# A change to a kernel

A Trainium2 kernel in raw Bass for eight cores. Each change is traced through the code before it is run; then its result is given, and at the end why.

## The inputs

From the reference program:

~~~python
kernel_name = 'mk_seq_postln_d2_jaxref_1024_09e852'
~~~

The reference program's inputs, by name, type and shape, before any split over the cores:

~~~text
L0_attn_x: float32 [8, 2048, 1024]
L0_attn_wq: float32 [1024, 256]
L0_attn_bq: float32 [256]
L0_attn_wqc: float32 [256, 896]
L0_attn_bqc: float32 [896]
L0_attn_wqr: float32 [1024, 128]
L0_attn_bqr: float32 [128]
L0_attn_wkv: float32 [1024, 256]
L0_attn_bkv: float32 [256]
L0_attn_wkr: float32 [1024, 128]
L0_attn_bkr: float32 [128]
L0_attn_wkc: float32 [256, 896]
L0_attn_bkc: float32 [896]
L0_attn_wv: float32 [256, 1024]
L0_attn_bv: float32 [1024]
L0_attn_wo: float32 [1024, 1024]
L0_attn_bo: float32 [1024]
L0_ffn_Wg: float32 [1024, 32]
L0_ffn_W1: float32 [32, 1024, 512]
L0_ffn_W2: float32 [32, 512, 1024]
L0_ffn_W3: float32 [32, 1024, 512]
L0_ffn_Ws1: float32 [1024, 1024]
L0_ffn_Ws2: float32 [1024, 1024]
L0_ffn_Ws3: float32 [1024, 1024]
L1_attn_wq: float32 [64, 1024]
L1_attn_wk: float32 [64, 1024]
L1_attn_wv: float32 [64, 1024]
L1_attn_wo: float32 [1024, 64]
L1_ffn_w_gate: int32 [3072, 1024]
L1_ffn_w_up: int32 [3072, 1024]
L1_ffn_w_down: int32 [1024, 3072]
~~~

## The kernel

This version passes the check below. Parts that the changes do not touch are left out, as marked.

~~~python
import math
import numpy as np
import ml_dtypes
import concourse.bass as bass
import concourse.mybir as mybir
from concourse.bass import IndirectOffsetOnAxis
from concourse.bass_utils import run_bass_kernel_spmd
F32 = mybir.dt.float32
BF16 = mybir.dt.bfloat16
I32 = mybir.dt.int32
U32 = mybir.dt.uint32
U8 = mybir.dt.uint8
# ... lines 13 to 15 left out
S = 2048
# ... lines 17 to 27 left out
for _c, _dd in UNITS:
    FIRST.append(FIRST[-1] + 4 * (_c + 1))
NSTEP = FIRST[-1]
STEP = []
for _u, (_c, _dd) in enumerate(UNITS):
    for _kb in range(4 * (_c + 1)):
        STEP.append((_u, _c, _dd, _kb))
MASKED = [0]
for _u, _c, _dd, _kb in STEP:
    MASKED.append(MASKED[-1] + (_kb >= 4 * _c))
# ... lines 38 to 40 left out
for _p in range(NSTEP // 2):
    SUMMED.append(SUMMED[-1] + (_p not in PAIR_LAST))
# ... lines 43 to 46 left out
AFTER = {q: p for p, q in enumerate(BEFORE) if q is not None}
# ... lines 48 to 51 left out
HSLOT = {u: i % 2 for i, u in enumerate(SWI)}
BANK = {"b0": 0, "b1": 1, "b2": 2, "b3": 3, "b4": 4, "b5": 5, "f6": 6, "f7": 7,
# ... lines 54 to 61 left out
def loads(p):
    if source(p)[0] in ("sh", "direct"):
        return [("wd", p, i) for i in range(6)]
    return [("wl", p)]
# ... lines 66 to 73 left out
def outproj_items(tt):
    out = []
    for hf in range(2):
        out += [([("op", tt, hf, i)], i == 3) for i in range(4)]
        out[-1][0].append(("oe", tt, hf))
# ... lines 79 to 84 left out
def norm_one(c):
# ... lines 86 to 88 left out
    for i in range(3):
        op[tc][i][0].append(("L1", ta, i))
        rt[ta][2 * i][0].append(("L1", tc, i))
    op[tc][5][0].append(("L2", ta))
    op[tc][6][0].append(("L3", ta))
    op[td][2][0].append(("L2", tb))
    op[td][4][0].append(("L3", tb))
    for late, tt in ((tb, tc), (tc, td)):
        rt[late][4][0].append(("L2", tt))
        rt[late][5][0].append(("L3", tt))
    if c:
        op[tb][0][0].insert(0, ("R2", c - 1))
        op[tb][4][0].insert(0, ("R3", c - 1))
        op[tb][6][0].append(("pl", 8 * c - 8))
        op[tb][7][0].append(("pl", 8 * c - 7))
        op[tb] = op[tb][:4] + [([("RX", c - 1), ("pf", c - 1)], True)] + op[tb][4:] + slot_table(c - 1)
    out = op[ta] + op[tb] + op[tc] + op[td] + rt[ta] + rt[tb] + rt[tc] + rt[td]
    if c == 2:
        out += [([("R2", c)], True), ([], True), ([], True), ([("RX", c), ("pf", c)], True), ([], True)]
        out += [([("R3", c)], True), ([], True), ([("pl", 8 * c), ("pl", 8 * c + 1)], True)] + slot_table(c)
    return out
def slot_table(c):
    out = [([("hot", 8 * c + i)] + ([("pl", 8 * c + i + 2)] if i < 6 else []), False) for i in range(7)]
    return out + [([("hot", 8 * c + 7), ("tb", c)], True)]
PACE = 0.9
def attention_steps(seq):
# ... lines 115 to 135 stand in the diff
    for c in range(NCH):
        e = FIRST[8 * c + 8]
        put(e + 2, ("SE", c), ("EV", 8 * c + 7))
        if c < 3:
            for i in range(4):
                put(e + 3 + (i if c else i // 2), ("RQ", c, i))
            put(e + (7 if c else 5), ("HL", c))
    queue, held, spread, credit = [], False, [], 0.0
    for g in range(NSTEP + 3):
        if g < NSTEP:
            seq.append(("S", g))
        if g >= 3:
            seq.append(("X", g - 3))
            if g % 2 == 0:
                seq.append(("SM", (g - 4) // 2))
        seq += fixed.get(g, [])
        for c in range(3):
            if g == FIRST[8 * c + 8] + (10 if c else 8):
                spread = [("BC", c, dd) for dd in range(8)]
        credit = min(credit + PACE, 2.0)
        if spread and not held:
            it = spread.pop(0)
            seq += [it, ("NO",) + it[1:]]
            if not spread:
                queue += norm_one(it[1])
        elif queue and (credit >= 1.0 or spread):
# ... lines 162 to 167 left out
def tail_steps(seq):
    def flat(slots):
        return [it for items, closed in slots for it in items]
    def gu(c, m):
        return [("gu", SH0, c, m)]
    def up(c, m):
        return [("up", SH0, c, m)]
    def dn(c, m):
        return [("dn", SH0, c, 2 * m), ("dn", SH0, c, 2 * m + 1)]
    def rows(tt):
        return [("tp", tt, 0, 0), ("tp", tt, 0, 1), ("te", tt, 0), ("tp", tt, 1, 0), ("tp", tt, 1, 1), ("te", tt, 1),
                ("xt", tt)]
    def logits(tt):
        return [("rt", tt, 0), ("rt", tt, 1), ("rl", tt)]
    def fold(tt):
        return [("rm", tt), ("re", tt)]
    seq += [("lt", c) for c in range(3)]
    seq += [("RQ", 3, i) for i in range(4)] + [("HL", 3)] + gu(0, 0) + gu(0, 1)
    for dd in range(8):
        seq += [("BC", 3, dd), ("NO", 3, dd)]
        if dd % 2:
            seq += [("ly3", 12 + dd // 2)]
        if dd == 4:
            seq += up(0, 0)
    seq += up(0, 1) + gu(0, 2) + [("cast", 14)] + loads(1)
# ... lines 193 to 199 stand in the diff
    seq += [("R2", 3)] + gu(2, 0) + [("RX", 3), ("pf", 3)] + up(2, 0) + gu(2, 1) + [("R3", 3)]
    seq += [("pl", 24), ("pl", 25)] + up(2, 1) + gu(2, 2)
    for j in range(24, 32):
        seq += [("hot", j)] + ([("pl", j + 2)] if j < 30 else [])
        if j == 25:
            seq += up(2, 2) + gu(2, 3)
        if j == 27:
            seq += up(2, 3) + dn(1, 1)
        if j == 29:
            seq += dn(1, 2) + dn(1, 3)
# ... lines 210 to 216 stand in the diff
def expert_steps(seq):
    late = loads(AFTER[0])
    for e in range(EXP):
        for m in range(4):
            seq.append(("eg", e, m))
            if e and m < 3:
                seq += [("ed", e - 1, 2 * m), ("ed", e - 1, 2 * m + 1), ("sc", 3 * (e - 1) + m)]
            if e + 1 < EXP and m < 3:
                b = 3 * (e + 1) + m
                seq.append(("tr", b))
                if b + NXG < NBLK:
                    seq.append(("gt", b + NXG))
            if e and m == 2:
                late += loads(AFTER[e]) if e in AFTER and AFTER[e] < FF0 else []
                if e == 27:
                    seq += [("lx2", c) for c in range(3)]
            take = 1 + m % 2
            seq += late[:take]
            late = late[take:]
    return late
def combine_steps(seq, late):
    for c in range(NCH):
        for m in range(4):
            seq.append(("gu", SH1, c, m))
            if c == 0:
# ... lines 242 to 245 left out
            else:
# ... lines 247 to 249 left out
                if (c, m) == (1, 1):
                    seq += late + loads(AFTER[31])
                if (c, m) == (2, 0):
                    seq += loads(AFTER[32])
    for tt in range(12, 16):
        combine_tile(seq, tt)
    seq += loads(AFTER[SH1])
    seq += [("Q", 0), ("M2b", 15), ("t2", 14), ("kv", 13), ("kv", 14), ("t2", 15), ("Q", 1), ("My", 15),
            ("kv", 15), ("en",), ("Q", 2), ("LM", 0), ("LM", 1), ("Q", 3)]
def combine_tile(seq, tt):
    for hf in range(2):
        seq.append(("dc", tt, hf))
    if tt + NYR < 16:
        seq.append(("yl", tt + NYR))
    seq.append(("M2a", tt))
    if tt >= 1:
        seq.append(("M2b", tt - 1))
    if tt >= 2:
        seq.append(("t2", tt - 2))
    if tt >= 3:
        seq.append(("kv", tt - 3))
def last_steps(seq):
# ... lines 272 to 275 left out
    for tt in range(4):
# ... lines 277 to 280 left out
    for i, (p, c) in enumerate(FFN_UNITS):
        for m in range(4):
            seq.append(("gu", p, c, m))
            tt = 4 * c + 4 + m
            if p == FF0 and c < 3:
                if m >= 2:
                    seq.append(("t3", tt - 2))
                seq += out(tt)
                if m:
                    seq.append(("N2b", tt - 1))
            if p == FF0 + 1 and c < 3:
                seq += [[("N2b", 4 * c + 7), ("t3", 4 * c + 6)], [("t3", 4 * c + 7)], [], []][m]
            if i:
                q, b = FFN_UNITS[i - 1]
                seq += [("dn", q, b, 2 * m), ("dn", q, b, 2 * m + 1)]
                if q == NPASS - 1:
                    seq.append(("Za", 4 * b + m))
                    if 4 * b + m:
                        seq.append(("Zb", 4 * b + m - 1))
                if m == 3 and b == 3 and q in AFTER:
                    seq += loads(AFTER[q])
    for t in range(4):
        seq += [("dn", NPASS - 1, 3, 2 * t), ("dn", NPASS - 1, 3, 2 * t + 1), ("Za", 12 + t), ("Zb", 11 + t)]
    seq.append(("Zb", 15))
def build_sequence():
    seq = []
    for c in range(NCH):
        seq += [("A", c, m) for m in (4, 5)] + [("RP", c, nm) for nm in "qk"] \
            + [("A", c, m) for m in range(4)] + [("G7", c)] + ([("B", c - 2)] if c >= 2 else [])
        if c + 2 < NCH:
# ... lines 311 to 325 stand in the diff
    combine_steps(seq, late)
    last_steps(seq)
    return seq
SEQ = build_sequence()
class SelfSem:
    def __init__(self, eng, handle):
        self.eng = eng
        self.handle = handle
        self.n = 0
    def mark(self, instr):
        self.n += 1
        return instr.then_inc(self.handle, 1)
    def wait(self):
        self.eng.wait_ge(self.handle, self.n)
class Kern:
    def __init__(self):
        nc = bass.Bass("TRN2", target_bir_lowering=False, dynamic_dma_scratch_size=8192)
        self.nc = nc
        self.sems = {}
        self.filled = {}
        self.taken = {}
        self.done = {}
        d = {}
        def din(name, shape, dt=F32):
            d[name] = nc.dram_tensor(name, shape, dt, kind="ExternalInput").ap()
        def dmid(name, shape, dt):
# ... lines 352 to 374 left out
        def sb(name, shape, dt):
            return nc.alloc_sbuf_tensor(name, shape, dt).ap()
        self.psum = nc.alloc_psum_tensor("psum", [128, 4096], F32).ap()
        self.bA = sb("bA_s", [128, 6], F32)
        self.bqc = sb("bqc_s", [128, 7], F32)
        self.bkc = sb("bkc_s", [128, 7], F32)
        self.tri = sb("tri_s", [128, 128], BF16)
        self.upper = sb("upper_s", [128, 128], BF16)
        self.identb = sb("identb_s", [128, 128], BF16)
        self.identf = sb("identf_s", [128, 128], F32)
        self.normsel = sb("normsel_s", [128, 64], BF16)
        self.sumsel = sb("sumsel_s", [128, 60], BF16)
        self.pairsel = sb("pairsel_s", [128, 64], BF16)
        self.diagsel = sb("diagsel_s", [128, 8], F32)
        self.iota = sb("iota_s", [128, 128], F32)
        self.number = sb("number_s", [128, 64], F32)
        self.wg = sb("wg_s", [128, 256], F32)
        self.foldsel = sb("foldsel_s", [128, 32], F32)
        self.negmb = sb("negmb", [128, 32], F32)
        self.nr = sb("nr", [128, 8], F32)
        self.diag = sb("diag", [128, 8], F32)
        self.mhalf = sb("mhalf", [128, 1], F32)
        self.st = sb("st", [128, 4 * 24], F32)
        self.lgc = sb("lgc", [128, 128], F32)
        self.m8 = sb("m8", [128, 32], F32)
        self.ix8 = sb("ix8", [128, 32], U32)
        self.ixf = sb("ixf", [128, 16], F32)
        self.t4 = sb("t4", [128, 16], F32)
        self.se = sb("se", [128, 4], F32)
        self.pos = sb("pos", [128, 16], F32)
        self.jj = sb("jj", [128, 16], F32)
        self.lane = sb("lane", [128, 16], F32)
        self.blk = sb("blk", [128, 16], F32)
# ... lines 408 to 414 stand in the diff
        return self.scr[:, off:off + elems * size].bitcast(dt)
    def memory(self):
        f = lambda off, n: self.at(off, n, F32)
        h = lambda off, n: self.at(off, n, BF16)
        self.y = f(0, 16 * 1024).rearrange("p (t d) -> p t d", t=16)
        self.wA = h(0, 6 * 1024).rearrange("p (m k n) -> p m k n", m=6, k=8)
        self.wc = {"k": h(12288, 1792).rearrange("p (k n) -> p k n", k=2),
# ... lines 422 to 429 stand in the diff
        self.k = h(98304, 32 * 512).rearrange("p (c d n) -> p c d n", c=4, d=8)
        self.v = h(131072, 128 * 128).rearrange("p (t d n) -> p t d n", t=16, d=8)
        self.wo = h(163840, 8192).rearrange("p (k n) -> p k n", k=8)
        self.sq = h(163840, 16 * 512).rearrange("p (i n) -> p i n", i=16)
        self.cos = [f(180224 + 4096 * i, 512) for i in range(2)]
        self.sin = [f(182272 + 4096 * i, 512) for i in range(2)]
        self.rot = {"q": f(188416, 512), "k": f(190464, 512)}
        self.rope = {"q": f(192512, 512), "k": f(194560, 512)}
        self.E = [h(180224 + 2048 * i, 1024).rearrange("p (i n) -> p i n", i=2) for i in range(NE)]
        self.xb = [h(o, 1024) for o in (190464, 206848)]
        self.hot = [f(190464 + 1024 * i, 256).rearrange("p (s n) -> p s n", s=2) for i in range(2)]
        self.val = [f(192512 + 1536 * i, 384).rearrange("p (s w b) -> p s w b", s=2, w=2) for i in range(2)]
        self.xtf = [f(o, 1024).rearrange("p (k n) -> p k n", k=8) for o in (192512, 90112)]
        self.sub = f(192512, 128)
        self.oh = h(193024, 512)
        self.tmp = f(194048, 512)
        self.xtb = [h(o, 1024).rearrange("p (k n) -> p k n", k=8) for o in (196608, 208896)]
        self.bo_f = f(196608, 1024)[64:65, :]
        self.biassel = h(203776, 128)[64:128, :]
        self.lgt = f(198656, 128)
        self.mtot = f(199168, 32)
        self.bo2 = h(200704, 1024)[64:128, :]
        self.ones = f(202752, 128)
        self.rec = f(203776, 512)[0:64, :]
        self.hl = h(205824, 512)
        self.xT = h(98304, 16 * 1024).rearrange("p (t k n) -> p t k n", t=16, k=8)
# ... lines 456 to 473 left out
        self.kv = h(94208, 2048).rearrange("p (t n) -> p t n", t=16)
# ... lines 475 to 480 left out
    def bank(self, slot, n=1):
        b = BANK[slot]
        return self.psum[:, b * 512:(b + n) * 512]
    def take(self, slot, key):
        n = self.taken.get(slot, 0)
        self.taken[slot] = n + 1
        self.filled[key] = (slot, n + 1)
        return n, self["free_" + slot], self["full_" + slot]
    def use(self, key):
        slot, n = self.filled[key]
        return self["full_" + slot], n, self["free_" + slot], slot
    def stats(self, tt):
        return self.st[:, (tt % 4) * 24:(tt % 4) * 24 + 24]
def pass_end(p):
    if SH0 < p < SH1:
        return ("ed", p - 1, 5)
    return ("dc", 15, 1) if p == SH1 else ("dn", p, 3, 7)
def fslot(i):
    return "f6" if i % 2 == 0 else "f7"
def xtf(K, tt):
    return K.xtf[tt % 2 if tt >= 12 else 0]
def filler(tt, i):
    return "f7" if tt < 12 else fslot(i)
def wait_pass(K, eng, p):
    if BEFORE[p] is not None:
        full, n, free, slot = K.use(pass_end(BEFORE[p]))
        eng.wait_ge(full, n)
    elif p == 1:
        eng.wait_ge(K["ctx"], NSTEP)
    elif p == 2:
        eng.wait_ge(K["ctx"], NSTEP)
        full, n, free, slot = K.use(("op", 15, 1))
        eng.wait_ge(full, n)
    elif p == 3:
# ... lines 515 to 526 stand in the diff
    for k in range(8):
        if order == 0 and k % 4 == 0:
            t.wait_ge(K["xt%d_%d" % (c % 2, k // 4)], 16 * (c // 2 + 1))
        mm = t.matmul(K.bank(slot), K.wA[:, m, k, :], x[:, k, :], start=(k == 0), stop=(k == 7))
    mm.then_inc(full, 1)
def pe_value(K, t, c, j):
    tt, hf = j // 2, j % 2
    if c == 0 and j == 0:
        t.wait_ge(K["wv"], 16)
# ... lines 536 to 547 stand in the diff
    nm, m = ("k", i) if i < 7 else ("q", i - 7)
    if c == 0 and i == 0:
        t.wait_ge(K["wkc"], 16)
    if c == 0 and i == 7:
        t.wait_ge(K["wqc"], 16)
# ... lines 553 to 563 stand in the diff
    mm.then_inc(full, 1)
def pe_norms(K, t, c, w, h):
    slot = "f7" if c == 3 else fslot(w)
    if h == 0:
        n, free, full = K.take(slot, ("N", c, w))
        if c == 0 and w == 0:
            t.wait_ge(K["const"], 16 * 14)
        if n:
            t.wait_ge(free, n)
    t.wait_ge(K["sq" + "qk"[w]], 8 * c + 4 * h + 4)
    for j in range(4):
        mm = t.matmul(K.bank(slot)[32 * j:32 * j + 32, :], K.normsel[:, 32 * h:32 * h + 32],
                      K.sq[:, 8 * w + 4 * h + j, :], start=(h == 0), stop=(h == 1))
    if h == 1:
        mm.then_inc(K["full_" + slot], 1)
def pe_bound(K, t, c):
    n, free, full = K.take("f7", ("B", c))
    t.wait_ge(free, n)
    t.wait_ge(K["diag"], c + 1)
# ... lines 583 to 591 stand in the diff
    j = max(kb - 4 * c, 0)
    ps = K.psum[:, (g % 2) * 1024:(g % 2 + 1) * 1024].rearrange("p (i n) -> p i n", i=2)
    for i in range(2):
        po = 64 * i
        mm = t.matmul(ps[:, i, 128 * j:512],
                      K.k[po:po + 64, kb // 4, dd, (kb % 4) * 128:(kb % 4 + 1) * 128],
                      K.q[po:po + 64, c, dd, 128 * j:512], start=True, stop=True)
    mm.then_inc(K["score"], 1)
def pe_context(K, t, g):
    u, c, dd, kb = STEP[g]
    nkb = 4 * (c + 1)
    if kb >= 4 * c:
# ... lines 604 to 611 stand in the diff
        mm = t.matmul(ps[64 * i:64 * i + 64, 128 * j:512], K.v[:, kb, dd, 64 * i:64 * i + 64],
                      K.E[g % NE][:, i, 128 * j:512], start=(kb == 0), stop=(kb == nkb - 1))
    mm.then_inc(K["ctx"], 1)
def pe_sums(K, t, pair):
    u, c, dd, kb = STEP[2 * pair]
    if dd == 0 and kb == 0:
        n, free, full = K.take("f6", ("SM", c))
        t.wait_ge(free, n)
    sel = K.sumsel[:, 28 - 4 * dd:60 - 4 * dd]
    for odd in (1, 0):
        j = max(kb + odd - 4 * c, 0)
        for i in range(2):
            row = 64 * odd + 32 * i
            mm = t.matmul(K.bank("f6")[row:row + 32, 128 * j:512], sel,
                          K.E[(2 * pair + odd) % NE][:, i, 128 * j:512],
                          start=(dd == 0 and kb == 0), stop=(dd == 7 and kb + 2 == 4 * (c + 1)))
    mm.then_inc(K["full_f6" if pair in PAIR_LAST else "summed"], 1)
def pe_broadcast(K, t, c, dd):
    slot = "f7" if c < 3 else fslot(dd)
    n, free, full = K.take(slot, ("BC", c, dd))
    t.wait_ge(free, n)
    t.wait_ge(K["hl"], c + 1)
    for i in range(2):
        r = 32 * i + 4 * dd
        mm = t.matmul(K.bank(slot)[64 * i:64 * i + 64, :], K.pairsel[:, r:r + 1].broadcast_to([128, 64]),
                      K.hl, start=True, stop=True)
# ... lines 638 to 646 left out
    slot = filler(tt, hf)
    if i == 0:
        n, free, full = K.take(slot, ("op", tt, hf))
# ... lines 650 to 654 left out
        mm = t.matmul(K.bank(slot), K.q[:, c, k, r * 128:(r + 1) * 128],
                      K.wo[:, k, hf * 512:(hf + 1) * 512], start=False, stop=(k == 7))
# ... lines 657 to 659 left out
    slot = filler(tt, hf)
    if i == 0:
        n, free, full = K.take(slot, ("tp", tt, hf))
# ... lines 663 to 667 left out
        mm = t.transpose(K.bank(slot)[:, j * 128:(j + 1) * 128], K.y[:, tt, k * 128:(k + 1) * 128],
                         K.identf)
    if i == 1:
        mm.then_inc(K["full_" + slot], 1)
def pe_router(K, t, tt, i):
    slot = filler(tt, tt)
    if i == 0:
        n, free, full = K.take(slot, ("rt", tt))
        t.wait_ge(free, n)
        for hf in range(2):
            f, m, evacuated, s = K.use(("tp", tt, hf))
            t.wait_ge(evacuated, m)
    for j in range(4):
        k = 4 * i + j
        mm = t.matmul(K.bank(slot)[32 * j:32 * j + 32, 0:128], K.wg[:, k * 32:(k + 1) * 32], xtf(K, tt)[:, k, :],
                      start=(i == 0), stop=(i == 1))
# ... lines 684 to 687 left out
    slot = filler(4 * c, 1)
    if i == 0:
        n, free, full = K.take(slot, ("tb", c))
# ... lines 691 to 693 left out
        mm = t.matmul(K.bank(slot)[:, 0:192], K.hot[j % 2][:, q, :], K.val[j % 2][:, q, :, :],
                      start=(i == 0 and q == 0), stop=(i == 7 and q == 1))
    mm.then_inc(K["full_" + slot if i == 7 else "placed"], 1)
def pe_router_fold(K, t, tt):
    slot = filler(tt, tt + 1)
    n, free, full = K.take(slot, ("rm", tt))
    t.wait_ge(free, n)
    f, m, evacuated, s = K.use(("rt", tt))
    t.wait_ge(evacuated, m)
    t.matmul(K.bank(slot)[:, 0:32], K.lgt, K.foldsel, start=True, stop=True).then_inc(full, 1)
def pe_prefix(K, t, c):
    slot = filler(4 * c, 0)
    n, free, full = K.take(slot, ("pf", c))
    t.wait_ge(free, n)
    t.wait_ge(K["M"], c + 1)
    ones = K.sumsel[:, 28:29].broadcast_to([128, 128])
    for r in range(4):
        o = K.bank(slot)[:, r * 32:(r + 1) * 32]
        mm = t.matmul(o, K.upper, K.M[:, r * 32:(r + 1) * 32], start=True, stop=False)
        for s in range(r):
            mm = t.matmul(o, ones, K.M[:, s * 32:(s + 1) * 32], start=False, stop=False)
        mm = t.matmul(o, ones, K.mrun, start=False, stop=True)
    mm.then_inc(full, 1)
def act_proj(K, a, c, m):
    full, n, free, slot = K.use(("A", c, m))
# ... lines 719 to 725 stand in the diff
    full, n, free, slot = K.use(("C", c, i))
    a.wait_ge(full, n)
    dst = K.k[:, c, m, :] if nm == "k" else K.q[:, c, m, :]
    b = K.bkc if nm == "k" else K.bqc
    a.activation(dst, K.bank(slot), AF.Gelu, bias=b[:, m:m + 1]).then_inc(free, 1)
def act_rope_gelu(K, a, c):
    a.wait_ge(K["roped"], 2 * c + 2)
    a.activation(K.q[:, c, 7, :], K.rope["q"], AF.Gelu).then_inc(K["g7"], 1)
    a.activation(K.k[:, c, 7, :], K.rope["k"], AF.Gelu).then_inc(K["g7"], 1)
def act_exp(K, a, g):
    u, c, dd, kb = STEP[g]
    a.wait_ge(K["score"], g + 1)
    if dd == 0 and kb == 0:
        full, n, copied, slot = K.use(("B", c))
        a.wait_ge(copied, n)
    if g >= NE:
        pair = (g - NE) // 2
        if pair in PAIR_LAST:
            full, n, copied, slot = K.use(("SM", PAIR_LAST[pair]))
            a.wait_ge(full, n)
        else:
            a.wait_ge(K["summed"], SUMMED[pair + 1])
    j = max(kb - 4 * c, 0)
    ps = K.psum[:, (g % 2) * 1024:(g % 2 + 1) * 1024].rearrange("p (i n) -> p i n", i=2)
    a.activation(K.E[g % NE][:, :, 128 * j:512], ps[:, :, 128 * j:512], AF.Exp,
# ... lines 751 to 770 left out
def dve_rope(K, v, c, nm):
    m = 4 if nm == "q" else 5
    full, n, free, slot = K.use(("A", c, m))
    if c == 0 and nm == "q":
        v.wait_ge(K["bias"], 16 * 4)
    if nm == "q":
# ... lines 777 to 780 left out
    ps, sin, r, x = K.bank(slot), K.sin[c % 2], K.rot[nm], K.rope[nm]
# ... lines 782 to 786 left out
def dve_value(K, v, c, j):
    tt, hf = 4 * c + j // 2, j % 2
    full, n, free, slot = K.use(("V", c, j))
# ... lines 790 to 793 left out
def dve_square(K, v, c, dd):
    if dd < 7:
        full, n, free, slot = K.use(("C", c, dd))
# ... lines 797 to 799 left out
    if c and dd == 0:
        full, n, free, slot = K.use(("N", c - 1, 1))
# ... lines 802 to 804 left out
def dve_norm_max(K, v, own, c, w):
    full, n, free, slot = K.use(("N", c, w))
# ... lines 807 to 816 left out
    full, n, free, slot = K.use(("B", c))
    v.wait_ge(full, n)
    v.tensor_copy(K.negmb[:, c * 8:(c + 1) * 8], K.bank(slot)[:, 0:8]).then_inc(free, 1)
def dve_mask(K, v, g):
    u, c, dd, kb = STEP[g]
    j = kb - 4 * c
# ... lines 823 to 826 left out
def dve_evac(K, v, u):
# ... lines 828 to 830 left out
        full, n, normed, slot = K.use(("BC", c - 1, dd))
        v.wait_ge(normed, n)
    v.tensor_copy(K.cx[:, dd, :], K.bank("d%d" % (4 + u % 2))).then_inc(K["cxe"], 1)
def dve_sums(K, v, c):
    full, n, free, slot = K.use(("SM", c))
# ... lines 836 to 846 left out
    full, n, free, slot = K.use(("SM", c))
# ... lines 848 to 853 left out
        full, n, free, slot = K.use(("BC", c - 1, 7))
# ... lines 855 to 858 left out
def dve_norm(K, v, c, dd):
    full, n, free, slot = K.use(("BC", c, dd))
    v.wait_ge(full, n)
    v.wait_ge(K["cxe"], 8 * c + dd + 1)
# ... lines 863 to 870 left out
def dve_outproj(K, v, tt, hf):
    full, n, free, slot = K.use(("op", tt, hf))
    if hf == 0:
        v.wait_ge(K["ly%d" % (tt // 4) if tt < 12 else "ly3_%d" % (tt - 12)], 16)
# ... lines 875 to 912 left out
    full, n, free, slot = K.use(("tp", tt, hf))
# ... lines 914 to 925 left out
        full, n, free, slot = K.use(("tp", tt, hf))
# ... lines 927 to 932 left out
        full, n, copied, slot = K.use(("tb", 2))
# ... lines 934 to 938 left out
    full, n, free, slot = K.use(("tp", tt, 1))
# ... lines 940 to 946 left out
        full, n, free, slot = K.use(("tp", tt, hf))
# ... lines 948 to 950 left out
    full, n, free, slot = K.use(("rt", tt))
# ... lines 952 to 957 left out
    full, n, free, slot = K.use(("pf", c))
# ... lines 959 to 983 left out
    v.scalar_tensor_tensor(K.lane, K.jj, -128.0, K.pos, ALU.mult, ALU.add).then_inc(K["slot"], 1)
# ... lines 985 to 1003 left out
    full, n, free, slot = K.use(("tb", c))
# ... lines 1005 to 1009 left out
    prior, m, added, s = K.use(("tb", c - 1))
# ... lines 1011 to 1024 left out
    full, n, free, slot = K.use(("rm", tt))
# ... lines 1026 to 1029 left out
        full, n, free, slot = K.use(("rm", 4 * c + r))
# ... lines 1031 to 1059 left out
def pe_gate_up(K, t, p, c, m):
    s = SET[p]
    if m == 0:
# ... lines 1063 to 1070 left out
        elif p == FF0:
            for tt in (4 * c + 2, 4 * c + 3):
                full, n, evacuated, slot = K.use(("t3", tt))
                t.wait_ge(evacuated, n)
    slot = "p%d" % (m % 2)
    n, free, full = K.take(slot, ("gu", p, c, m))
# ... lines 1077 to 1086 left out
def pe_down(K, t, p, c, j):
# ... lines 1088 to 1094 left out
    slot = "d%d" % (4 + hf)
    n, free, full = K.take(slot, ("dn", p, c, j))
    if n:
        t.wait_ge(free, n)
    else:
        t.wait_ge(K["cxe"], 32)
    for k in range(4):
        mm = t.matmul(K.bank(slot), hb[:, k, r * 128:(r + 1) * 128],
                      K.w2[s][:, k, hf * 512:(hf + 1) * 512], start=(k == 0), stop=(k == 3))
# ... lines 1104 to 1112 left out
    slot = "d%d" % (4 + hf)
    n, free, full = K.take(slot, ("dc", tt, hf))
    t.wait_ge(free, n)
    for k in range(4):
        mm = t.matmul(K.bank(slot), hb[:, k, r * 128:(r + 1) * 128],
                      K.w2[s][:, k, hf * 512:(hf + 1) * 512], start=(k == 0), stop=False)
    t.wait_ge(K["yr%d" % (tt % NYR)], 16 * (tt // NYR + 1))
    for j in range(4):
        mm = t.matmul(K.bank(slot), K.identb, K.yr[tt % NYR][:, j, hf * 512:(hf + 1) * 512], start=False, stop=(j == 3))
    mm.then_inc(full, 1)
def pe_expert_gate_up(K, t, e, m):
    p = e + 1
    s = SET[p]
    if m == 0:
        t.wait_ge(K[LOADED[p][0]], LOADED[p][1])
        for b in (3 * e + 1, 3 * e + 2):
            full, n, evacuated, slot = K.use(("tr", b))
            t.wait_ge(evacuated, n)
    slot = "p%d" % (m % 2)
    n, free, full = K.take(slot, ("eg", e, m))
# ... lines 1133 to 1148 left out
    slot = "d%d" % (4 + hf)
    n, free, full = K.take(slot, ("ed", e, j))
    t.wait_ge(free, n)
    for k in range(4):
        mm = t.matmul(K.bank(slot), hb[:, k, r * 128:(r + 1) * 128],
                      K.w2[s][:, k, hf * 512:(hf + 1) * 512], start=(k == 0), stop=(k == 3))
    mm.then_inc(full, 1)
def pe_rows(K, t, b):
    slot = fslot(b)
    n, free, full = K.take(slot, ("tr", b))
# ... lines 1159 to 1161 left out
        mm = t.transpose(K.bank(slot).bitcast(BF16)[:, k * 128:(k + 1) * 128],
                         K.xg[b % NXG][:, k * 128:(k + 1) * 128], K.identb)
    mm.then_inc(full, 1)
def pe_rows_back(K, t, tt, norm):
    slot = "d%d" % (4 + tt % 2) if norm == 3 and tt < 4 else fslot(tt)
    n, free, full = K.take(slot, ("t%d" % norm, tt))
# ... lines 1168 to 1170 left out
        mm = t.transpose(K.bank(slot).bitcast(BF16)[:, k * 128:(k + 1) * 128],
                         K.xb2[tt % 2][:, k * 128:(k + 1) * 128], K.identb)
    mm.then_inc(full, 1)
def pe_keyval(K, t, tt):
    slot = fslot(tt)
    n, free, full = K.take(slot, ("kv", tt))
    t.wait_ge(free, n)
    f, m, evacuated, s = K.use(("t2", tt))
    t.wait_ge(evacuated, m)
# ... lines 1180 to 1182 left out
        mm = t.matmul(K.bank(slot)[:, 0:128], K.xT[:, tt, k, :], K.l1wkv[:, k, :],
                      start=(k == 0), stop=(k == 7))
    mm.then_inc(full, 1)
def pe_query(K, t, c):
    slot = "d%d" % (4 + c % 2)
    n, free, full = K.take(slot, ("Q", c))
    t.wait_ge(free, n)
    for tt in (4 * c + 2, 4 * c + 3):
        f, m, evacuated, s = K.use(("t2", tt))
        t.wait_ge(evacuated, m)
    o = K.bank(slot)[0:64, :].rearrange("p (t n) -> p t n", t=4)
    for k in range(8):
        mm = t.matmul(o, K.l1wq[:, k, :], K.xT[:, 4 * c:4 * c + 4, k, :], start=(k == 0), stop=(k == 7))
    mm.then_inc(full, 1)
def pe_energy(K, t):
    n, free, full = K.take("p0", ("en",))
    t.wait_ge(free, n)
    for tt in (14, 15):
        f, m, evacuated, s = K.use(("kv", tt))
        t.wait_ge(evacuated, m)
    for tt in range(16):
        mm = t.matmul(K.bank("p0")[0:64, 0:64], K.kv[:, tt, 64:128], K.kv[:, tt, 0:64],
                      start=(tt == 0), stop=(tt == 15))
    mm.then_inc(full, 1)
def pe_linear_map(K, t, hf):
    slot = fslot(hf)
    n, free, full = K.take(slot, ("LM", hf))
    t.wait_ge(free, n)
    f, m, evacuated, s = K.use(("en",))
    t.wait_ge(evacuated, m)
    t.matmul(K.bank(slot)[0:64, :], K.en, K.l1wo[:, hf * 512:(hf + 1) * 512], start=True,
             stop=True).then_inc(full, 1)
def pe_linear_out(K, t, tt, hf):
    slot = lslot(tt, hf)
    n, free, full = K.take(slot, ("ou", tt, hf))
    t.wait_ge(free, n)
    f, m, evacuated, s = K.use(("LM", hf))
    t.wait_ge(evacuated, m)
    f, m, evacuated, s = K.use(("Q", tt // 4))
    t.wait_ge(evacuated, m)
# ... lines 1223 to 1225 left out
    full, n, free, slot = K.use(("gu", p, c, m))
# ... lines 1227 to 1233 left out
    full, n, free, slot = K.use(("eg", e, m))
# ... lines 1235 to 1238 left out
    full, n, free, slot = K.use(("tr", b))
# ... lines 1240 to 1246 left out
    full, n, free, slot = K.use(("ed", e, j))
# ... lines 1248 to 1261 left out
    full, n, free, slot = K.use(("t3", tt - 2) if tt >= 2 else ("t2", tt + 14))
# ... lines 1263 to 1271 left out
    full, n, free, slot = K.use(("t%d" % norm, tt))
# ... lines 1273 to 1276 left out
    full, n, free, slot = K.use(("Q", c))
# ... lines 1278 to 1281 left out
    full, n, free, slot = K.use(("LM", 1))
# ... lines 1283 to 1292 left out
    full, n, free, slot = K.use(("gu", p, c, m))
# ... lines 1294 to 1296 left out
def dve_down(K, v, p, c, j):
    full, n, free, slot = K.use(("dn", p, c, j))
    tt, hf = 4 * c + j // 2, j % 2
# ... lines 1300 to 1306 left out
    else:
        f, m, added, s = K.use(("dn", p - 1, c, j))
# ... lines 1309 to 1318 left out
    full, n, free, slot = K.use(("eg", e, m))
# ... lines 1320 to 1326 left out
    full, n, free, slot = K.use(("ed", e, j))
# ... lines 1328 to 1336 left out
def dve_combine(K, v, tt, hf):
    full, n, free, slot = K.use(("dc", tt, hf))
    f, m, added, s = K.use(("dn", SH0, tt // 4, 2 * (tt % 4) + hf))
# ... lines 1340 to 1346 left out
    full, n, free, slot = K.use(("ou", tt, hf))
# ... lines 1348 to 1365 left out
    prior = ("t%d" % norm, tt - 2) if tt >= 2 else ("t%d" % (norm - 1), tt + 14)
    if prior in K.filled:
        full, n, free, slot = K.use(prior)
# ... lines 1369 to 1371 left out
def dve_keyval(K, v, tt):
    full, n, free, slot = K.use(("kv", tt))
    v.wait_ge(full, n)
    v.tensor_copy(K.kv[:, tt, :], K.bank(slot)[:, 0:128]).then_inc(free, 1)
def dve_energy(K, v):
    full, n, free, slot = K.use(("en",))
# ... lines 1378 to 1380 left out
    full, n, free, slot = K.use(("LM", 0))
# ... lines 1382 to 1408 left out
def tensor_program(K, t):
    for it in SEQ:
        kind, at = it[0], it[1:]
        if kind == "A":
            pe_proj(K, t, *at)
        elif kind == "V":
# ... lines 1415 to 1417 left out
        elif kind == "N":
# ... lines 1419 to 1443 left out
        elif kind == "dn":
# ... lines 1445 to 1455 left out
        elif kind == "kv":
# ... lines 1457 to 1465 left out
def scalar_program(K, a):
    for it in SEQ:
        kind, at = it[0], it[1:]
        if kind == "A" and at[1] < 4:
# ... lines 1470 to 1478 left out
        elif kind == "L2" and at[0] >= 12:
# ... lines 1480 to 1506 left out
def vector_program(K, v):
    own = SelfSem(v, K["dve"])
    v.memset(K.mrun, 0.0)
    for it in SEQ:
# ... lines 1511 to 1515 left out
        elif kind == "V":
# ... lines 1517 to 1521 left out
        elif kind == "NQ":
            dve_norm_max(K, v, own, at[0], 0)
        elif kind == "NM":
# ... lines 1525 to 1542 left out
        elif kind == "L1":
            dve_norm1_stats(K, v, own, *at)
        elif kind == "L2" and at[0] < 12:
# ... lines 1546 to 1566 left out
        elif kind == "dn":
# ... lines 1568 to 1574 left out
        elif kind in ("M2a", "N2a", "Za"):
            dve_aggregate(K, v, at[0], {"M": 2, "N": 3, "Z": 4}[kind[0]])
        elif kind == "M2b" or (kind == "N2b" and at[0] >= 4):
            dve_norm_row(K, v, at[0], 2 if kind == "M2b" else 3)
        elif kind == "kv":
# ... lines 1580 to 1593 left out
def pool_square(K, g, c, dd):
    if dd < 7:
        full, n, free, slot = K.use(("C", c, 7 + dd))
# ... lines 1597 to 1599 left out
    if c and dd == 0:
        full, n, free, slot = K.use(("N", c - 1, 0))
# ... lines 1602 to 1604 left out
def pool_bound(K, g, own, c):
    for w in range(2):
        full, n, free, slot = K.use(("N", c, w))
# ... lines 1608 to 1616 left out
        full, n, free, slot = K.use(("B", c - 1))
        g.wait_ge(full, n)
    g.tensor_scalar(K.diag, K.diagsel, nr(6), None, ALU.mult).then_inc(K["diag"], 1)
def pool_cast(K, g, k):
    if k >= 2:
        g.wait_ge(K["cast%d" % (k % 2)], 16 * (k // 2))
    if k == 14:
        g.wait_ge(K["ly3_1"], 16)
    g.dma_start(K.stage[k], K.d["wex"][STAGED[k]],
                max_dma_last_dim=4096).then_inc(K["cast%d" % (k % 2)], 16)
# ... lines 1627 to 1635 left out
        full, n, free, slot = K.use(("gu", SH0, 3, 3))
        g.wait_ge(full, n)
    g.memset(K.xg[i], 0.0).then_inc(K["xgz"], 1)
def pool_gather(K, g, b):
# ... lines 1640 to 1648 left out
        full, n, free, slot = K.use(("tr", b - NXG))
        g.wait_ge(full, n)
    g.indirect_dma_start(K.xg[b % NXG], None, K.xn1, IndirectOffsetOnAxis(K.token[:, b:b + 1], 0),
                         bounds_check=K.edge["rows"], oob_is_err=False).then_inc(K["xg%d" % (b % NXG)], 16)
def pool_scatter(K, g, b):
    for hf in range(2):
        full, n, evacuated, slot = K.use(("ed", b // 3, 2 * (b % 3) + hf))
        g.wait_ge(evacuated, n)
# ... lines 1657 to 1659 left out
def pool_weights(K, g, p, i):
    s, (kind, w) = SET[p], source(p)
    if p == SH0 and i in (0, 4):
        full, n, free, slot = K.use(("op", 7 if i == 0 else 11, 1))
# ... lines 1664 to 1666 left out
    src = K.d["wsh" if kind == "sh" else "wex"][w][:, 2048 * i:2048 * (i + 1)]
    if i < 4:
        g.dma_start(K.w13f[s][:, 2048 * i:2048 * (i + 1)], src).then_inc(K[LOADED[p][0]], 16)
    else:
        g.dma_start(K.w2f[s][:, 2048 * (i - 4):2048 * (i - 3)], src).then_inc(K[LOADED[p][3]], 16)
# ... lines 1672 to 1683 left out
def gpsimd_program(K, g):
    own = SelfSem(g, K["pool"])
    K.edge = {"rows": g.to_reg(S - 1), "pairs": g.to_reg(4 * S - 1)}
# ... lines 1687 to 1696 left out
    for it in SEQ:
        kind, at = it[0], it[1:]
        if kind == "lx":
            full, n, free, slot = K.use(("A", at[0] - 2, 3))
# ... lines 1701 to 1706 left out
        elif kind == "NM":
            pool_bound(K, g, own, *at)
        elif kind == "lwo":
            for w in range(2):
                full, n, free, slot = K.use(("N", 3, w))
                g.wait_ge(full, n)
            g.dma_start(K.wo, K.d["wo"].rearrange("p (k n) -> p k n", k=8)).then_inc(K["wo"], 16)
        elif kind == "cast":
            pool_cast(K, g, *at)
        elif kind == "gt":
# ... lines 1717 to 1725 left out
        elif kind in ("M2a", "N2a", "Za"):
            pool_rstd(K, g, own, at[0], {"M": 2, "N": 3, "Z": 4}[kind[0]])
def sync_rope_tables(K, s, c):
    s.dma_start(K.cos[c % 2], K.d["ropecos"][:, c * 512:(c + 1) * 512]).then_inc(K["cs%d" % (c % 2)], 16)
    s.dma_start(K.sin[c % 2], K.d["ropesin"][:, c * 512:(c + 1) * 512]).then_inc(K["cs%d" % (c % 2)], 16)
def sync_constants(K, s):
    d = K.d
    for i in range(2):
        s.wait_ge(K["xt0_%d" % i], 16)
    s.dma_start(K.normsel, d["normsel"]).then_inc(K["const"], 16)
    s.dma_start(K.ones, d["ones"]).then_inc(K["const"], 16)
    s.dma_start(K.diagsel, d["diagsel"]).then_inc(K["const"], 16)
    s.dma_start(K.sumsel, d["sumsel"]).then_inc(K["const"], 16)
    s.dma_start(K.pairsel, d["pairsel"]).then_inc(K["const"], 16)
    s.dma_start(K.tri, d["tri"]).then_inc(K["const"], 16)
    s.dma_start(K.upper, d["upper"]).then_inc(K["const"], 16)
    s.dma_start(K.identb, d["identb"]).then_inc(K["const"], 16)
    s.dma_start(K.identf, d["identf"]).then_inc(K["const"], 16)
    s.dma_start(K.iota, d["iota"]).then_inc(K["const"], 16)
    s.dma_start(K.number, d["number"]).then_inc(K["const"], 16)
    s.dma_start(K.wg, d["wg"]).then_inc(K["const"], 16)
    s.dma_start(K.biassel, d["biassel"]).then_inc(K["const"], 16)
    s.dma_start(K.foldsel, d["foldsel"]).then_inc(K["const"], 16)
    sync_rope_tables(K, s, 1)
    s.dma_start(K.bo_f, d["bo"]).then_inc(K["bo"], 16)
def sync_rows_in(K, s, c):
# ... lines 1752 to 1757 stand in the diff
    s.dma_start(K.y[:, 4 * c:4 * c + 4, :],
                K.d["xr"].rearrange("(t p) d -> p t d", p=128)[:, 4 * c:4 * c + 4, :]).then_inc(
                    K["ly%d" % c], 16)
def sync_last_rows_in(K, s, tt):
    full, n, normed, slot = K.use(("BC", 3, 2 * (tt - 12) + 1))
    s.wait_ge(normed, n)
    full, n, normed, slot = K.use(("BC", 3, 2 * (tt - 12)))
    s.wait_ge(normed, n)
    s.dma_start(K.y[:, tt, :], K.d["xr"][tt * 128:(tt + 1) * 128, :]).then_inc(K["ly3_%d" % (tt - 12)], 16)
def sync_weights(K, s, p):
    wait_pass(K, s, p)
    k = STAGED.index(p - 1)
    s.wait_ge(K["cast%d" % (k % 2)], 16 * (k // 2 + 1))
    s.dma_start(K.w13f[SET[p]], K.stage[k][:, 0:8192]).then_inc(K[LOADED[p][0]], 16)
    s.dma_start(K.w2f[SET[p]], K.stage[k][:, 8192:12288]).then_inc(K[LOADED[p][3]], 16)
def sync_tokens(K, s, c, again):
    if not again:
        s.wait_ge(K["score"], FIRST[31] + 4 * (c + 1))
        for i in range(2):
            s.wait_ge(K["x1s%d" % i], 16 * (2 * c + 2))
    elif c < 3:
        full, n, free, slot = K.use(("ed", 26, 5))
        s.wait_ge(full, n)
    else:
        for i in range(NOG):
# ... lines 1783 to 1790 left out
        full, n, free, slot = K.use(("dc", tt - NYR, 1))
# ... lines 1792 to 1794 left out
def sync_program(K, s):
# ... lines 1796 to 1802 left out
    for it in SEQ:
# ... lines 1804 to 1807 left out
        elif kind == "ly":
# ... lines 1809 to 1811 left out
        elif kind == "L2":
# ... lines 1813 to 1836 left out
    K = Kern()
# ... lines 1838 to 1856 left out
def prep_shared(inputs):
    f = np.float32
    bf = ml_dtypes.bfloat16
    a = {nm: np.asarray(inputs["L0_attn_" + nm], f) for nm in
# ... lines 1861 to 1895 left out
    w = {nm: np.asarray(inputs["L0_ffn_" + nm], f) for nm in ("Wg", "W1", "W2", "W3", "Ws1", "Ws2", "Ws3")}
# ... lines 1897 to 1902 left out
    gate, up = (np.asarray(inputs["L1_ffn_w_" + nm]).T for nm in ("gate", "up"))
# ... lines 1904 to 1906 left out
    l1 = {nm: np.asarray(inputs["L1_attn_" + nm], f).T for nm in ("wq", "wk", "wv", "wo")}
# ... lines 1908 to 1911 left out
def kernel(**inputs):
    x = np.asarray(inputs["L0_attn_x"], np.float32)
    shared = prep_shared(inputs)
    K = build_program()
    in_maps = []
    for c in range(8):
# ... lines 1918 to 1921 left out
        in_maps.append(m)
    res = run_bass_kernel_spmd(K.nc, in_maps, core_ids=list(range(8)))
    return np.stack([np.asarray(r["y_out"]) for r in res.results], axis=0)
~~~

## The check

Each version is built for the chip and then run in the instruction-level simulator with its race detector on. The run must end, and the outputs must be finite and agree with the reference within bounds. A version can fail by a data race, a semaphore race, a deadlock, NaN or inf, wrong values, a read of memory that it has not written, or a refusal by the build. The simulator fills memory that was never written with NaN and refuses most reads of bytes that still belong to an earlier tile.

## Change 1, to the kernel above

~~~diff
--- before.py
+++ after.py
@@ -115,21 +115,20 @@
     fixed = {}
     def put(g, *items):
         fixed.setdefault(g, []).extend(items)
-    put(12, *[("N", 3, 0, h) for h in range(2)], ("NQ", 3))
-    put(14, *[("N", 3, 1, h) for h in range(2)])
-    put(15, ("NM", 3))
+    for k in range(24):
+        put(1 + 3 * k // 2, ("V", 1 + k // 8, k % 8))
+    put(9, *[("N", 3, 0, h) for h in range(2)], ("NQ", 3))
+    put(12, *[("N", 3, 1, h) for h in range(2)], ("NM", 3))
     put(3, ("B", 2))
-    put(18, ("lwo",))
+    put(13, ("lwo",), ("cast", 2))
     put(24, ("B", 3))
-    put(19, ("cast", 2))
-    put(22, ("cast", 3))
-    for k in range(4, 10):
-        put(46 + 25 * (k - 4), ("cast", k))
+    put(40, ("ly", 1), ("ly", 2))
+    for k in range(3, 11):
+        put(20 + 20 * (k - 3), ("cast", k))
     put(188, *[("wd", SH0, i) for i in range(4)])
-    for k in range(10, 13):
-        put(206 + 25 * (k - 10), ("cast", k))
+    for k in range(11, 14):
+        put(200 + 22 * (k - 11), ("cast", k))
     put(270, ("wd", SH0, 4), ("wd", SH0, 5))
-    put(288, ("cast", 13))
     for u in range(31):
         if u % 8 != 7:
             put(FIRST[u + 1] + 2, ("EV", u))
@@ -193,7 +192,7 @@
     seq += flat(outproj_items(12)) + up(0, 2) + gu(0, 3) + flat(outproj_items(13))
     seq += [("L1", 12, i) for i in range(3)] + up(0, 3) + gu(1, 0)
     seq += flat(outproj_items(14)) + [("L3", 12), ("L2", 12), ("L3", 13)] + dn(0, 0) + flat(outproj_items(15))
-    seq += loads(2) + rows(12) + [("L2", 13)] + dn(0, 1) + rows(13) + [("L1", 14, i) for i in range(3)]
+    seq += loads(2) + [("cast", 15)] + rows(12) + [("L2", 13)] + dn(0, 1) + rows(13) + [("L1", 14, i) for i in range(3)]
     seq += up(1, 0) + gu(1, 1) + logits(12) + [("L3", 14), ("L2", 14)] + dn(0, 2) + fold(12) + logits(13)
     seq += [("L3", 15)] + up(1, 1) + dn(0, 3) + fold(13) + rows(14) + [("L2", 15)] + gu(1, 2) + rows(15)
     seq += logits(14) + up(1, 2) + gu(1, 3) + fold(14) + logits(15) + up(1, 3) + dn(1, 0) + fold(15)
@@ -210,7 +209,7 @@
     seq += [("tb", 3)] + [("gt", b) for b in range(4)] + loads(3)
     for m in range(4):
         seq += gu(3, m) + up(3, m) + dn(2, m)
-    seq += [("gt", 4), ("gt", 5), ("cast", 15)]
+    seq += [("gt", 4), ("gt", 5)]
     seq += dn(3, 0) + dn(3, 1) + dn(3, 2) + dn(3, 3)
     for b in range(3):
         seq += [("tr", b), ("gt", b + NXG)]
@@ -311,15 +310,13 @@
             seq.append(("lx", c + 2))
         if c == 1:
             seq += [("cast", 0), ("cast", 1)]
-        for j in range(8):
-            seq.append(("V", c, j))
-            if c and j % 2:
-                seq.append(("N", c - 1, j // 4, j // 2 % 2))
-        if c:
-            seq += [("NQ", c - 1), ("NM", c - 1)]
+        if c == 0:
+            seq += [("V", 0, j) for j in range(8)]
+        else:
+            seq += [("N", c - 1, w, h) for w in range(2) for h in range(2)] + [("NQ", c - 1), ("NM", c - 1)]
         for i in range(14):
             seq.append(("C", c, i))
-    seq += [("ly", 0), ("ly", 1), ("ly", 2)]
+    seq += [("ly", 0)]
     attention_steps(seq)
     tail_steps(seq)
     late = expert_steps(seq)
@@ -408,7 +405,7 @@
         self.wt = sb("wt", [128, 16], F32)
         self.M = sb("M", [128, 128], BF16)
         self.mrun = sb("mrun", [128, 32], BF16)
-        self.scr = sb("scratch", [128, 210944], U8)
+        self.scr = sb("scratch", [128, 212992], U8)
         self.memory()
     def at(self, off, elems, dt):
         size = 2 if dt == BF16 else 4
@@ -422,8 +419,10 @@
                    "q": h(15872, 1792).rearrange("p (k n) -> p k n", k=2)}
         self.wv = h(19456, 2048).rearrange("p (k n) -> p k n", k=2)
         self.xt = [h(23552 + 8192 * i, 4096).rearrange("p (k n) -> p k n", k=8) for i in range(2)]
-        self.lat = {"kv": h(39936, 1024).rearrange("p (k n) -> p k n", k=2),
-                    "q": h(41984, 1024).rearrange("p (k n) -> p k n", k=2)}
+        self.lat = {("kv", c): h(o, 1024).rearrange("p (k n) -> p k n", k=2)
+                    for c, o in enumerate((39936, 206848, 208896, 210944))}
+        for c in range(4):
+            self.lat["q", c] = h(41984, 1024).rearrange("p (k n) -> p k n", k=2)
         self.bv_b = f(44032, 1024)
         self.cx = f(49152, 8 * 512).rearrange("p (d n) -> p d n", d=8)
         self.q = h(65536, 32 * 512).rearrange("p (c d n) -> p c d n", c=4, d=8)
@@ -515,12 +514,14 @@
         eng.wait_ge(K["score"], NSTEP)
         full, n, free, slot = K.use(("gu", SH0, 2, 3))
         eng.wait_ge(full, n)
+def p_slot(c, i):
+    return "b%d" % ((i if c == 0 else 28 + 20 * (c - 1) + (i if i < 6 else i - 8)) % 6)
 def pe_proj(K, t, c, m):
     x = K.xt[c % 2]
     if c == 0:
         t.wait_ge(K["wA%d" % m], 16)
     order = (m - 4) % 6
-    slot = "b%d" % ((28 * c + order) % 6)
+    slot = p_slot(c, order)
     n, free, full = K.take(slot, ("A", c, m))
     if n:
         t.wait_ge(free, n)
@@ -536,12 +537,12 @@
     if j == 0:
         full, n, evacuated, slot = K.use(("A", c, 1))
         t.wait_ge(evacuated, n)
-    slot = "b%d" % ((28 * c + 6 + j) % 6)
+    slot = p_slot(0, 6 + j) if c == 0 else "f7"
     n, free, full = K.take(slot, ("V", c, j))
     if n:
         t.wait_ge(free, n)
     for k in range(2):
-        mm = t.matmul(K.bank(slot), K.lat["kv"][:, k, tt * 128:(tt + 1) * 128],
+        mm = t.matmul(K.bank(slot), K.lat["kv", c][:, k, tt * 128:(tt + 1) * 128],
                       K.wv[:, k, hf * 512:(hf + 1) * 512], start=(k == 0), stop=(k == 1))
     mm.then_inc(full, 1)
 def pe_content(K, t, c, i):
@@ -553,11 +554,11 @@
     if i == 7:
         full, n, evacuated, slot = K.use(("A", c, 3))
         t.wait_ge(evacuated, n)
-    slot = "b%d" % ((28 * c + 14 + i) % 6)
+    slot = p_slot(c, 14 + i)
     n, free, full = K.take(slot, ("C", c, i))
     if n:
         t.wait_ge(free, n)
-    src = K.lat["kv"] if nm == "k" else K.lat["q"]
+    src = K.lat["kv" if nm == "k" else "q", c]
     for k in range(2):
         mm = t.matmul(K.bank(slot), K.wc[nm][:, k, m * 128:(m + 1) * 128], src[:, k, :],
                       start=(k == 0), stop=(k == 1))
@@ -583,9 +584,10 @@
     t.matmul(K.bank("f7")[:, 0:8], K.ones, K.diag, start=True, stop=True).then_inc(full, 1)
 def pe_score(K, t, g):
     u, c, dd, kb = STEP[g]
+    if g < 2:
+        for b in (2 * g, 2 * g + 1):
+            t.wait_ge(K["free_b%d" % b], K.taken["b%d" % b])
     if g == 0:
-        for b in range(6):
-            t.wait_ge(K["free_b%d" % b], K.taken["b%d" % b])
         t.wait_ge(K["g7"], 8)
     if g >= 2:
         t.wait_ge(K["exp"], g - 1)
@@ -604,8 +606,11 @@
         t.wait_ge(K["msk"], MASKED[g + 1])
     else:
         t.wait_ge(K["exp"], g + 1)
-    if kb == 0 and u >= 2:
-        t.wait_ge(K["cxe"], u - 1)
+    if kb == 0:
+        if u < 2:
+            t.wait_ge(K["free_b%d" % (4 + u)], K.taken["b%d" % (4 + u)])
+        else:
+            t.wait_ge(K["cxe"], u - 1)
     j = max(kb - 4 * c, 0)
     ps = K.bank("d%d" % (4 + u % 2))
     for i in range(2):
@@ -719,7 +724,7 @@
     a.wait_ge(full, n)
     if c == 0 and m == 0:
         a.wait_ge(K["bias"], 16 * 4)
-    a.activation(K.lat["kv" if m < 2 else "q"][:, m % 2, :], K.bank(slot), AF.Gelu,
+    a.activation(K.lat["kv" if m < 2 else "q", c][:, m % 2, :], K.bank(slot), AF.Gelu,
                  bias=K.bA[:, m:m + 1]).then_inc(free, 1)
 def act_content(K, a, c, i):
     nm, m = ("k", i) if i < 7 else ("q", i - 7)
@@ -1752,6 +1757,7 @@
     if c == 0:
         full, n, free, slot = K.use(("C", 3, 13))
         s.wait_ge(full, n)
+    if c == 1:
         for j in (6, 7):
             full, n, evacuated, slot = K.use(("V", 3, j))
             s.wait_ge(evacuated, n)
~~~

### Trace

1. The diff, hunk by hunk.
- `attention_steps`: 24 `("V", 1..3, j)` items go to steps 1 to 35. N/NQ/NM of chunk 3, `lwo` and the casts move earlier, and `("ly", 1), ("ly", 2)` go to step 40.
- Tail: `("cast", 15)` moves up behind `loads(2)`.
- `build_sequence`: V stays only for c = 0. For c >= 1 the eight V are gone from between A and C, and N, NQ, NM remain there.
- `scr` goes from 210944 to 212992 bytes.
- `K.lat` is keyed by (name, c): kv at 39936, 206848, 208896, 210944, and q shared at 41984.
- `p_slot` replaces the b-bank arithmetic, and V of c >= 1 uses f7.
- `pe_score` and `pe_context`: the six-bank wait is split into b0/b1, b2/b3, b4, b5.
- `sync_rows_in`: the wait on V(3,6) and V(3,7) moves from c == 0 to c == 1.

2. Space. The small tensors add up as 24+28+28+3*256+512+128+120+128+32+512+256+1024+128+128+32+32+4+384+512+128+128+64+64+16+4*64 = 5436, then `wt` 64, `M` 256, `mrun` 64, giving 5820. With `scr` the sum is 218812, and about 68 more if each is padded to 32 bytes. The Trainium skill's SBUF page gives 224 KiB active, 229376 bytes. Less `dynamic_dma_scratch_size=8192` that is 221184. About 2.3 KB remain. The new kv buffer of c = 3 ends at 210944+2048 = 212992, exactly the end of `scr`. This closes.

3. Bank rotation. For c = 0, `i % 6` covers 28 takes. For c = 1 the base is 28, A takes 28..33 and C (14+i-8) takes 34..47. For c = 2 the base is 48. The numbering is consecutive, and every take waits on its slot's own `free` count. Slot order closes.

4. Split waits. Score 0 writes banks 0 and 1 and waits b0, b1. Score 1 waits b2, b3. Context of u = 0 waits b4, and u = 1 waits b5. Does any score of chunk 3 read `K.k`/`K.q` before the last C is evacuated? Chunk 3 starts at step 8*(4+8+12) = 192, and all six frees have been waited on PE by X of step 4. Closed by the waits on `free_b0` to `free_b5` together.

5. f7 and the values. V(1,0) at step 1 waits for the free of N(2,1); V(1,1) follows at 2, B(2) at 3, V(1,2) at 4, N(3,0) at 9, N(3,1) at 12, B(3) at 24, V(3,7) at 35. Steps 3, 9, 12 and 24 carry no V, since `1 + 3 * k // 2` gives 1, 2, 4, 5, 7, 8, 10, 11, and so on. Does context read `K.v` of tt 4..15 before its evacuation? Chunk 1 first needs tt = 4 at X(36). PE's V(2,0) at 13 has already waited for the free of V(1,7) through later f7 takes, and B(3) at 24 and V(3,0) at 25 do so for chunk 2. The BC(0) takes from step 40 cover chunk 3. Closed by `if n: t.wait_ge(free, n)`.

6. `ly`. `y` chunk 0 is bytes 0..16384, over `wA` and part of `wc`; its wait on C(3,13) full covers those PE reads. Chunks 1 and 2 are 16384..49152, over `wv` (19456), `xt`, lat kv 0, lat q and `bv_b` (44032). These are still used by V until step 35. `if c == 1:` waits for the evacuation of V(3,6) and V(3,7), and ly 2 follows on the same sequencer. Closed.

7. New kv buffers against their aliases. 206848 is `xb[1]` and 208896 is `xtb[1]`; `hl` ends at 205824+1024 = 206848. The norm work that uses `xb` and `xtb` enters the queue after BC(0,7), hence after step 40 and after the V reads. No overlap in time appears in the printed lines.

8. Casts. The order 0..15 is kept, and each k >= 2 waits `16 * (k // 2)` on its parity's semaphore, so one is in flight per semaphore. For k = 15 the wait is cast1 >= 112, met by cast 13 at step 244. Closed.

9. The removed V block and the waits that went with it. `pe_value` holds `if j == 0: ... K.use(("A", c, 1)); t.wait_ge(evacuated, n)`. ACT writes `K.lat["kv", c]` in A(c,0) and A(c,1) and increments the b-slot's free. `pe_content` reads `src = K.lat["kv" if nm == "k" else "q", c]` for i = 0..6. Does `pe_content` wait for that write itself? Its printed lines, joined by the diff, are complete: wkc and wqc for c == 0, then `if i == 7:` with A(c,3), then the slot's free. For i = 0 there is no wait on A(c,1). Formerly V(c,0) stood ahead of C(c,0) on PE and supplied it. In chunk 0 it still does.

10. Can the slot wait stand in? For c = 1, C(1,0) takes number 34, slot b4. The previous take of b4 is 28, A(1,4), which DVE's rope evacuates, not ACT's latent write. C(1,1) takes 35, b5, previous A(1,5), rope again. C(1,2) takes 36, b0, previous A(1,0), and C(1,3) waits for A(1,1). So only from C(1,3) on is the whole kv latent known to be written. C(1,0) and C(1,1) read both halves k = 0, 1, and C(1,2) reads half 1, before that.

11. Does another PE wait between A(1,1) and C(1,0) carry the order? A(1,2) and A(1,3) wait for slots last used by chunk 0's C. N(0,w,h) waits `K["sq" + "qk"[w]]` at 4 and 8, and its squares come from chunk 0's content and rope, which precede A(1,0) in ACT's stream. Those squares' remaining lines are left out, but their printed inputs are `("C", c, ...)` of chunk 0. The f6/f7 frees belong to earlier norms. For c = 2 and 3, B(c-2) waits `diag`, again from older norms. DVE's rope for chunk 1 waits for A(1,4) and A(1,5), and an earlier ACT G7 at most. None of these depends on ACT's A(1,1). PE and ACT have separate instruction streams ordered only by semaphores, as the skill's architecture page states.

12. Is the failure a never-written read instead? Kv bytes of chunk 1 at 206848 have no earlier writer, so with a late ACT C(1,0) would be a read of memory that was never written. But between A(1,1) and C(1,0) PE runs 16 full matmuls of A(1,2) and A(1,3) and all N(0) matmuls behind square waits. ACT very likely finishes in time, so the data would come out right. What remains on every schedule is an unordered write and read of the same SBUF bytes.

13. Weighing. Space, banks, f7, `ly` and the casts close. The removed V items took away the order between ACT's write of `lat["kv", c]` and PE's C(c,0) for c = 1, 2, 3, and it is met first at C(1,0). The race detector should report it there, ahead of any value comparison.

Verdict before the run: it fails with a data race (chance of passing: 5 in 100).

### Result

The version failed with a data race.

~~~text
RaceCondition: Single-core race (core 0)
READ(scratch) without proper synchronization with prior op WRITE(scratch) which is Activation instruction #21, but this READ is only synchronized with Activation instructions through #20.
Prior Instruction I-16998 : ACT Activation out=[dt.bfloat16@scratch_set+103424:[[106496, 128], [1, 512]]] in=[dt.float32@psum_set:[[4096, 128], [1, 512]], dt.float32@bA_s_set:[[6, 128], [1, 1]], 1, 0] func=ActivationFunctionType.Gelu  update:S[free_b0]++1
Current Instruction I-251 :  PE Matmult out=[dt.float32@psum_set+2048:[[4096, 128], [1, 512]]] in=[dt.bfloat16@scratch_set+103424:[[106496, 128], [1, 512]], dt.bfloat16@scratch_set+6144:[[106496, 128], [1, 128]]] start_tensor_calc=True stop_tensor_calc=False tile_size=(128, 128) tile_position=(0, 0) 
~~~

## Trying a fix

Steps 9 to 11 found this fault. Activation #21, writing byte 206848 (2 * 103424) and incrementing `free_b0`, is A(1,0); the Matmult into `b4` (offset 2048) is C(1,0), whose waits reach only #20, C(0,13). `pe_content` must wait for A(c,1), once per chunk.

~~~diff
--- before.py
+++ after.py
@@ -550,4 +550,7 @@
     if c == 0 and i == 0:
         t.wait_ge(K["wkc"], 16)
+    if i == 0:
+        full, n, evacuated, slot = K.use(("A", c, 1))
+        t.wait_ge(evacuated, n)
     if c == 0 and i == 7:
         t.wait_ge(K["wqc"], 16)
~~~

The wait covers A(c,1), and A(c,0) stands before it on the same engine, so both halves of the latent are ordered before C(c,0) in every chunk. Both precede C(c,0) in the sequence, and neither needs C(c,0), so no cycle arises. No space or count changes. The remaining risk is a later race that this one hid, likely around the moved f7 values or the aliases at 206848 and 208896; the printed waits speak against one. Chance of passing: 88 in 100.

The patched version passed the check.

The pass confirms that waiting for A(c,1) orders the latent before content, and no hidden race showed in the moved values or aliases; the patched version was not run on a chip. The patch cures the fault. In chunk 0 the wait adds nothing, since V(0,0) already waited. It keeps the whole change; C(c,0) to C(c,2) can no longer start before ACT finishes A(c,1). No other printed place needs mending.

## Why change 1 failed

The deciding rule comes from the Trainium skill's architecture page: engines run in parallel and meet only at semaphores, and unsynced access to the same memory is a real hazard. Before the change, V(c,0) carried the wait `if j == 0:` in `pe_value` ahead of the content items on PE. One wait serves both halves because the skill calls ACT's queue strict FIFO. A chip could read stale bytes (not run).

The trace in hindsight. The trace's forecast was right. Steps 9 and 10 decided it: the wait removed with V(c,0), then the slot arithmetic. Takes 34 to 37 recount to b4, b5, b0, b1, so C(1,3) is the first content item of chunk 1 whose slot wait covers A(1,1).

A slip in step 11: "The f6/f7 frees belong to earlier norms". For c = 2 the preceding f7 take is B(0), and for c = 3 it is B(1); at c = 1 no f6/f7 free is awaited. The conclusion stands. Step 6 is loose as well: of the bytes it lists, V of chunks 1 to 3 does not use `xt`, lat kv 0 or lat q, whose last PE reads are A and C items covered by the wait on C(3,13) in `ly` 0; `wv` is what PE's V still reads until step 35.

The failing run settles step 11's doubt about a hidden order for the named pair, and the patched version's pass bears out the closings of steps 2 to 8 as far as the check reaches. Step 11 rested partly on left-out square and rope lines, step 4 on the unprinted d4/d5 bank map, step 8 on the casts' order and semaphores without the unprinted placement of `K.stage`, and step 12's "very likely" was a guess.

To carry over. When work is moved away from its place in an engine's stream, list the semaphore waits it carried and check, for each later instruction on that engine that reads or writes what those waits guarded, whether its own waits, such as a slot's free count, or waits still ahead of it in that stream, reach the other engine's access.
